# Rescheduling of the attention edge loop: step order and pipeline stages of the transposes, main matmuls and kv products

A Trainium2 kernel in raw Bass, reviewed for correctness before it was run.

## The reference

~~~python
import numpy as np
import jax
import jax.numpy as jnp
def _softmax(x, axis=-1):
    return jax.nn.softmax(x, axis=axis)
def _gelu(x):
    return jax.nn.gelu(x, approximate=True)
def _silu(x):
    return jax.nn.silu(x)
def _sigmoid(x):
    return jax.nn.sigmoid(x)
def _layernorm(x, axis=-1, eps=1e-05):
    m = jnp.mean(x, axis=axis, keepdims=True)
    v = jnp.var(x, axis=axis, keepdims=True)
    return (x - m) / jnp.sqrt(v + eps)
def _scatter_add(tgt, idx, src, axis=0):
    return tgt.at[idx].add(src)
def _segment_sum(src, seg, n):
    return jax.ops.segment_sum(src, seg, n)
kernel_name = 'mk_gnn_resnorm_d4_gnn_r16_85355c'
def setup_inputs(seed: int=0):
    np.random.seed(seed)
    _w = jnp.asarray
    def _rec_inputs():
        import jax
        import jax.numpy as jnp
        _gk = jax.random.key(seed)
        x = -0.0005121 + 1.001 * jax.random.normal(jax.random.fold_in(_gk, 1), (3125, 64), jnp.float32)
        _s = jax.random.randint(jax.random.fold_in(_gk, 2), (50000,), 0, 3125, jnp.int32)
        _d = jax.random.randint(jax.random.fold_in(_gk, 3), (50000,), 0, 3125, jnp.int32)
        _loop = jnp.arange(3125, dtype=jnp.int32)
        src = jnp.concatenate([_s, _d, _loop])
        dst = jnp.concatenate([_d, _s, _loop])
        _o = jnp.argsort(dst, stable=True)
        src = src[_o]
        dst = dst[_o]
        edge_attr_16 = 0.000196303 + 1.00016 * jax.random.normal(jax.random.fold_in(_gk, 11), (103125, 16), jnp.float32)
        edge_attr_64 = 1.36993e-05 + 0.999972 * jax.random.normal(jax.random.fold_in(_gk, 12), (103125, 64), jnp.float32)
        edge_attr_9 = 0.000739051 + 0.999958 * jax.random.normal(jax.random.fold_in(_gk, 13), (103125, 9), jnp.float32)
        return (x, src, dst, edge_attr_16, edge_attr_64, edge_attr_9)
    x, src, dst, edge_attr_16, edge_attr_64, edge_attr_9 = _rec_inputs()
    def _L0_gnn_setup():
        import jax, jax.numpy as jnp
        import numpy as np
        N = 3125
        E = 50000
        IN_NF = 64
        HID = 128
        OUT_NF = 64
        L = 4
        EH = HID // 2
        C = 1.0
        def _w(k, shape):
            return jax.random.normal(k, shape, dtype=jnp.float32) / np.sqrt(shape[-2]).astype(np.float32)
        key = jax.random.key(seed)
        ks = jax.random.split(key, 10)
        h = jax.random.normal(ks[0], (N, IN_NF), dtype=jnp.float32)
        edges = jax.random.randint(ks[1], (2, E), 0, N, dtype=jnp.int32)
        return {'h': h, 'edges': edges, 'W_in': _w(ks[2], (IN_NF, HID)), 'b_in': jnp.zeros((HID,), jnp.float32), 'eW1': _w(ks[3], (L, 2 * HID, EH)), 'eb1': jnp.zeros((L, EH), jnp.float32), 'eW2': _w(ks[4], (L, EH, EH)), 'eb2': jnp.zeros((L, EH), jnp.float32), 'nW1': _w(ks[5], (L, HID + EH, HID)), 'nb1': jnp.zeros((L, HID), jnp.float32), 'nW2': _w(ks[6], (L, HID, HID)), 'nb2': jnp.zeros((L, HID), jnp.float32), 'W_out': _w(ks[7], (HID, OUT_NF)), 'b_out': jnp.zeros((OUT_NF,), jnp.float32)}
    _L0_gnn_all = _L0_gnn_setup()
    _L0_gnn_in = {k: v for k, v in _L0_gnn_all.items() if k in ('W_in', 'b_in', 'eW1', 'eb1', 'eW2', 'eb2', 'nW1', 'nb1', 'nW2', 'nb2', 'W_out', 'b_out')}
    del _L0_gnn_all
    def _L1_gnn_setup():
        import jax, jax.numpy as jnp
        import numpy as np
        N, E = (625, 20000)
        D, S, HE = (64, 9, 64)
        H, DQK, DV = (8, 16, 16)
        OK, OV = (H * DQK, H * DV)
        EPS_BN = 1e-05
        def tensor_product(x_e, sh, w, C):
            acc = sh[:, 0:1] * (x_e @ C[:, 0, :])
            for s in range(1, S):
                acc = acc + sh[:, s:s + 1] * (x_e @ C[:, s, :])
            return acc * w
        def mlp2(x, w1, b1, w2, b2):
            return jax.nn.relu(x @ w1 + b1) @ w2 + b2
        key = jax.random.key(seed)
        ks = jax.random.split(key, 20)
        g = lambda k, shape, fan: jax.random.normal(k, shape, jnp.float32) / np.float32(np.sqrt(fan))
        return {'tfn_features': jax.random.normal(ks[0], (N, D), jnp.float32), 'edge_features': jax.random.normal(ks[1], (E, HE), jnp.float32), 'edge_sh': jax.random.normal(ks[2], (E, S), jnp.float32), 'Wq': g(ks[3], (D, OK), D), 'Cqk': g(ks[4], (D, S, OK), D * S), 'Cv': g(ks[5], (D, S, OV), D * S), 'k_w1': g(ks[6], (HE, HE), HE), 'k_b1': jnp.zeros((HE,), jnp.float32), 'k_w2': g(ks[7], (HE, OK), HE), 'k_b2': jnp.zeros((OK,), jnp.float32), 'v_w1': g(ks[8], (HE, HE), HE), 'v_b1': jnp.zeros((HE,), jnp.float32), 'v_w2': g(ks[9], (HE, OV), HE), 'v_b2': jnp.zeros((OV,), jnp.float32), 'W_out': g(ks[10], (OV, D), OV), 'W_self': g(ks[11], (D, D), D), 'gamma': jnp.ones((D,), jnp.float32), 'beta': jnp.zeros((D,), jnp.float32), 'edge_index': jax.random.randint(ks[12], (2, E), 0, N, dtype=jnp.int32)}
    _L1_gnn_all = _L1_gnn_setup()
    _L1_gnn_in = {k: v for k, v in _L1_gnn_all.items() if k in ('Wq', 'Cqk', 'Cv', 'k_w1', 'k_b1', 'k_w2', 'k_b2', 'v_w1', 'v_b1', 'v_w2', 'v_b2', 'W_out', 'W_self', 'gamma', 'beta')}
    del _L1_gnn_all
    def _L2_gnn_setup():
        import jax, jax.numpy as jnp
        import numpy as np
        N_NODES = 6250
        N_EDGES = 100000
        HIDDEN = 64
        EDGE_DIM = 16
        key = jax.random.key(seed)
        ks = jax.random.split(key, 9)
        x = jax.random.normal(ks[0], (N_NODES, HIDDEN), dtype=jnp.float32)
        edge_index = jax.random.randint(ks[1], (2, N_EDGES), 0, N_NODES, dtype=jnp.int32)
        edge_attr = jax.random.normal(ks[2], (N_EDGES, EDGE_DIM), dtype=jnp.float32)
        s1 = 1.0 / np.sqrt(HIDDEN * 2 + EDGE_DIM)
        s2 = 1.0 / np.sqrt(HIDDEN)
        s3 = 1.0 / np.sqrt(HIDDEN * 2)
        W1 = jax.random.uniform(ks[3], (HIDDEN * 2 + EDGE_DIM, HIDDEN), jnp.float32, -s1, s1)
        b1 = jax.random.uniform(ks[4], (HIDDEN,), jnp.float32, -s1, s1)
        W2 = jax.random.uniform(ks[5], (HIDDEN, HIDDEN), jnp.float32, -s2, s2)
        b2 = jax.random.uniform(ks[6], (HIDDEN,), jnp.float32, -s2, s2)
        W3 = jax.random.uniform(ks[7], (HIDDEN * 2, HIDDEN), jnp.float32, -s3, s3)
        b3 = jax.random.uniform(ks[8], (HIDDEN,), jnp.float32, -s3, s3)
        return {'x': x, 'edge_index': edge_index, 'edge_attr': edge_attr, 'W1': W1, 'b1': b1, 'W2': W2, 'b2': b2, 'W3': W3, 'b3': b3}
    _L2_gnn_all = _L2_gnn_setup()
    _L2_gnn_in = {k: v for k, v in _L2_gnn_all.items() if k in ('W1', 'b1', 'W2', 'b2', 'W3', 'b3')}
    del _L2_gnn_all
    def _L3_gnn_setup():
        import jax, jax.numpy as jnp
        import numpy as np
        N_NODES = 6250
        N_EDGES = 100000
        D_FEAT = 64
        key = jax.random.key(seed)
        k1, k2 = jax.random.split(key)
        x = jax.random.normal(k1, (N_NODES, D_FEAT), dtype=jnp.float32)
        edge_index = jax.random.randint(k2, (2, N_EDGES), 0, N_NODES, dtype=jnp.int64)
        return {'x': x, 'edge_index': edge_index}
    _L3_gnn_all = _L3_gnn_setup()
    _L3_gnn_in = {k: v for k, v in _L3_gnn_all.items() if k in ()}
    del _L3_gnn_all
    return {'x': x, 'src': src, 'dst': dst, 'edge_attr_16': edge_attr_16, 'edge_attr_64': edge_attr_64, 'edge_attr_9': edge_attr_9, 'L0_gnn_W_in': _L0_gnn_in['W_in'], 'L0_gnn_b_in': _L0_gnn_in['b_in'], 'L0_gnn_eW1': _L0_gnn_in['eW1'], 'L0_gnn_eb1': _L0_gnn_in['eb1'], 'L0_gnn_eW2': _L0_gnn_in['eW2'], 'L0_gnn_eb2': _L0_gnn_in['eb2'], 'L0_gnn_nW1': _L0_gnn_in['nW1'], 'L0_gnn_nb1': _L0_gnn_in['nb1'], 'L0_gnn_nW2': _L0_gnn_in['nW2'], 'L0_gnn_nb2': _L0_gnn_in['nb2'], 'L0_gnn_W_out': _L0_gnn_in['W_out'], 'L0_gnn_b_out': _L0_gnn_in['b_out'], 'L1_gnn_Wq': _L1_gnn_in['Wq'], 'L1_gnn_Cqk': _L1_gnn_in['Cqk'], 'L1_gnn_Cv': _L1_gnn_in['Cv'], 'L1_gnn_k_w1': _L1_gnn_in['k_w1'], 'L1_gnn_k_b1': _L1_gnn_in['k_b1'], 'L1_gnn_k_w2': _L1_gnn_in['k_w2'], 'L1_gnn_k_b2': _L1_gnn_in['k_b2'], 'L1_gnn_v_w1': _L1_gnn_in['v_w1'], 'L1_gnn_v_b1': _L1_gnn_in['v_b1'], 'L1_gnn_v_w2': _L1_gnn_in['v_w2'], 'L1_gnn_v_b2': _L1_gnn_in['v_b2'], 'L1_gnn_W_out': _L1_gnn_in['W_out'], 'L1_gnn_W_self': _L1_gnn_in['W_self'], 'L1_gnn_gamma': _L1_gnn_in['gamma'], 'L1_gnn_beta': _L1_gnn_in['beta'], 'L2_gnn_W1': _L2_gnn_in['W1'], 'L2_gnn_b1': _L2_gnn_in['b1'], 'L2_gnn_W2': _L2_gnn_in['W2'], 'L2_gnn_b2': _L2_gnn_in['b2'], 'L2_gnn_W3': _L2_gnn_in['W3'], 'L2_gnn_b3': _L2_gnn_in['b3']}
def reference(x, src, dst, edge_attr_16, edge_attr_64, edge_attr_9, L0_gnn_W_in, L0_gnn_b_in, L0_gnn_eW1, L0_gnn_eb1, L0_gnn_eW2, L0_gnn_eb2, L0_gnn_nW1, L0_gnn_nb1, L0_gnn_nW2, L0_gnn_nb2, L0_gnn_W_out, L0_gnn_b_out, L1_gnn_Wq, L1_gnn_Cqk, L1_gnn_Cv, L1_gnn_k_w1, L1_gnn_k_b1, L1_gnn_k_w2, L1_gnn_k_b2, L1_gnn_v_w1, L1_gnn_v_b1, L1_gnn_v_w2, L1_gnn_v_b2, L1_gnn_W_out, L1_gnn_W_self, L1_gnn_gamma, L1_gnn_beta, L2_gnn_W1, L2_gnn_b1, L2_gnn_W2, L2_gnn_b2, L2_gnn_W3, L2_gnn_b3):
    import jax
    import jax.numpy as jnp
    def _L0_gnn_ref(h, edges, W_in, b_in, eW1, eb1, eW2, eb2, nW1, nb1, nW2, nb2, W_out, b_out):
        import jax, jax.numpy as jnp
        import numpy as np
        N = 3125
        E = 50000
        IN_NF = 64
        HID = 128
        OUT_NF = 64
        L = 4
        EH = HID // 2
        C = 1.0
        def _w(k, shape):
            return jax.random.normal(k, shape, dtype=jnp.float32) / np.sqrt(shape[-2]).astype(np.float32)
        row, col = (edges[0], edges[1])
        h = h @ W_in + b_in
        def layer(hc, p):
            w1, b1, w2, b2, m1, c1, m2, c2 = p
            m = jnp.concatenate([hc[row], hc[col]], axis=1)
            m = jax.nn.silu(m @ w1 + b1)
            m = jax.nn.silu(m @ w2 + b2)
            agg = jax.ops.segment_sum(m, row, num_segments=N) * C
            z = jnp.concatenate([hc, agg], axis=1)
            z = jax.nn.silu(z @ m1 + c1)
            z = z @ m2 + c2
            return (hc + z, None)
        h, _ = jax.lax.scan(layer, h, (eW1, eb1, eW2, eb2, nW1, nb1, nW2, nb2))
        return h @ W_out + b_out
    def _L1_gnn_ref(tfn_features, edge_features, edge_sh, Wq, Cqk, Cv, k_w1, k_b1, k_w2, k_b2, v_w1, v_b1, v_w2, v_b2, W_out, W_self, gamma, beta, edge_index):
        import jax, jax.numpy as jnp
        import numpy as np
        N, E = (625, 20000)
        D, S, HE = (64, 9, 64)
        H, DQK, DV = (8, 16, 16)
        OK, OV = (H * DQK, H * DV)
        EPS_BN = 1e-05
        def tensor_product(x_e, sh, w, C):
            acc = sh[:, 0:1] * (x_e @ C[:, 0, :])
            for s in range(1, S):
                acc = acc + sh[:, s:s + 1] * (x_e @ C[:, s, :])
            return acc * w
        def mlp2(x, w1, b1, w2, b2):
            return jax.nn.relu(x @ w1 + b1) @ w2 + b2
        edge_dst, edge_src = (edge_index[0], edge_index[1])
        n = tfn_features.shape[0]
        q = (tfn_features @ Wq).reshape(n, H, DQK)
        x_dst = tfn_features[edge_dst]
        wk = mlp2(edge_features, k_w1, k_b1, k_w2, k_b2)
        wv = mlp2(edge_features, v_w1, v_b1, v_w2, v_b2)
        k = tensor_product(x_dst, edge_sh, wk, Cqk).reshape(-1, H, DQK)
        v = tensor_product(x_dst, edge_sh, wv, Cv).reshape(-1, H, DV)
        attn = jnp.einsum('ehd,ehd->eh', q[edge_src], k)
        amax = jax.ops.segment_max(attn, edge_src, num_segments=n)
        ex = jnp.exp(attn - amax[edge_src])
        denom = jax.ops.segment_sum(ex, edge_src, num_segments=n)
        alpha = ex / (denom[edge_src] + 1e-16)
        upd = jax.ops.segment_sum(v * alpha[..., None], edge_src, num_segments=n)
        upd = upd.reshape(n, OV) @ W_out
        out = tfn_features @ W_self + upd
        mu = out.mean(axis=0)
        var = out.var(axis=0)
        return (out - mu) * jax.lax.rsqrt(var + EPS_BN) * gamma + beta
    def _L2_gnn_ref(x, edge_index, edge_attr, W1, b1, W2, b2, W3, b3):
        import jax, jax.numpy as jnp
        import numpy as np
        N_NODES = 6250
        N_EDGES = 100000
        HIDDEN = 64
        EDGE_DIM = 16
        src, dst = (edge_index[0], edge_index[1])
        m_in = jnp.concatenate([x[src], x[dst], edge_attr], axis=-1)
        h = jax.nn.silu(m_in @ W1 + b1)
        messages = jax.nn.silu(h @ W2 + b2)
        agg = jax.ops.segment_sum(messages, dst, num_segments=x.shape[0])
        node_in = jnp.concatenate([x, agg], axis=-1)
        return jax.nn.silu(node_in @ W3 + b3)
    def _L3_gnn_ref(x, edge_index):
        import jax, jax.numpy as jnp
        import numpy as np
        N_NODES = 6250
        N_EDGES = 100000
        D_FEAT = 64
        from_, to_ = (edge_index[0], edge_index[1])
        n = x.shape[0]
        deg = jax.ops.segment_sum(jnp.ones_like(to_, dtype=x.dtype), to_, num_segments=n)
        deg_inv = jnp.where(deg > 0, 1.0 / jnp.sqrt(deg), 0.0)
        norm = deg_inv[from_] * deg_inv[to_]
        m_j = norm[:, None] * x[from_]
        out = jax.ops.segment_sum(m_j, to_, num_segments=n)
        return out
    edge_index = jnp.stack([src, dst])
    x = _layernorm(x + _L0_gnn_ref(x, edge_index, L0_gnn_W_in, L0_gnn_b_in, L0_gnn_eW1, L0_gnn_eb1, L0_gnn_eW2, L0_gnn_eb2, L0_gnn_nW1, L0_gnn_nb1, L0_gnn_nW2, L0_gnn_nb2, L0_gnn_W_out, L0_gnn_b_out), axis=-1)
    x = _layernorm(x + _L1_gnn_ref(x, edge_attr_64, edge_attr_9, L1_gnn_Wq, L1_gnn_Cqk, L1_gnn_Cv, L1_gnn_k_w1, L1_gnn_k_b1, L1_gnn_k_w2, L1_gnn_k_b2, L1_gnn_v_w1, L1_gnn_v_b1, L1_gnn_v_w2, L1_gnn_v_b2, L1_gnn_W_out, L1_gnn_W_self, L1_gnn_gamma, L1_gnn_beta, edge_index), axis=-1)
    x = _layernorm(x + _L2_gnn_ref(x, edge_index, edge_attr_16, L2_gnn_W1, L2_gnn_b1, L2_gnn_W2, L2_gnn_b2, L2_gnn_W3, L2_gnn_b3), axis=-1)
    x = _layernorm(x + _L3_gnn_ref(x, edge_index), axis=-1)
    return x
_drawn_inputs = setup_inputs
def setup_inputs(seed=0):
    import zlib
    import numpy as np
    out = dict(_drawn_inputs(seed))
    spreads = {'L0_gnn_b_in': (0.0, 0.1),
     'L0_gnn_eb1': (0.0, 0.1),
     'L0_gnn_eb2': (0.0, 0.1),
     'L0_gnn_nb1': (0.0, 0.499),
     'L0_gnn_nb2': (0.0, 0.368),
     'L0_gnn_b_out': (0.0, 0.8),
     'L1_gnn_k_b1': (0.0, 0.1),
     'L1_gnn_k_b2': (0.0, 0.1),
     'L1_gnn_v_b1': (0.0, 0.1),
     'L1_gnn_v_b2': (0.0, 0.1),
     'L1_gnn_gamma': (1.0, 0.2),
     'L1_gnn_beta': (0.0, 0.1)}
    factors = {}
    for name, (base, spread) in spreads.items():
        noise = np.random.default_rng([zlib.crc32(name.encode()), seed]).standard_normal(out[name].shape)
        drawn = base * np.exp(spread * noise) if base else spread * noise
        out[name] = jnp.asarray(drawn.astype(out[name].dtype))
    for name, factor in factors.items():
        out[name] = (out[name] * factor).astype(out[name].dtype)
    return out
~~~

## The kernel before

This version passed the check below.

Parts that the change does not touch are left out, as marked.

~~~python
from contextlib import ExitStack
import concourse.bass as bass
from concourse import mybir
ALU = mybir.AluOpType
ACT = mybir.ActivationFunctionType
AX = mybir.AxisListType
F32 = mybir.dt.float32
BF16 = mybir.dt.bfloat16
I32 = mybir.dt.int32
P = 128
N = 3125
NE = 103125
NB = -(-N // P)
NPAD = NB * P
GT = 4
GE = GT * P
G = (NE + NB * (GE - 1)) // GE
G += G % 2
T = G * GT
SLOTS = T * P
EC = -(-NE // P)
ETAIL = NE - (P - 1) * EC
SC = 13
assert EC % SC == 0
D = 64
HID = 128
LAYERS = 4
CH = 5
CHN = CH * P
HALF = CHN // 2
BIG = 1.0e30
REC = 4
NOKEY = 255
class Engines:
    def __init__(self, nc, ctx):
        self.nc, self.ctx = nc, ctx
        self.eng = {"pe": nc.tensor, "dve": nc.vector, "act": nc.scalar, "pool": nc.gpsimd, "sp": nc.sync}
        self.sem, self.count = {}, {}
        for n in ("pe", "dve", "act", "pool"):
            self.semaphore(n)
    def semaphore(self, name):
        if name not in self.sem:
            self.sem[name] = self.ctx.enter_context(self.nc.semaphore("s_" + name))
            self.count[name] = 0
        return self.sem[name]
class Phase:
    def __init__(self, n, unroll=1, lead=None):
        self.n, self.unroll, self.steps, self.lead, self.late = n, unroll, [], lead, ()
    def step(self, eng, name, waits, fn, stage=0, dma=0, apart=False):
        self.steps.append((eng, name, waits.split(), fn, stage, dma, apart))
    def counts(self):
        turns = self.n + max(s[4] for s in self.steps)
# ... lines 53 to 61 left out
    def emit(self, E, base):
# ... lines 63 to 70 left out
        for key in self.counts():
            E.semaphore(key)
        def turn(t, j0, static):
            for eng, name, waits, fn, stage, dma, apart in self.steps:
                e = E.eng[eng]
                if static and not 0 <= t - stage < self.n:
# ... lines 77 to 100 left out
                for key, v in need.items():
# ... lines 102 to 106 left out
                    else:
                        e.wait_ge(E.sem[key], base[key] + v[1] * (16 * v[0]))
                        if eng == "sp":
                            e.nop(nofuse=True)
                if apart and need:
                    e.nop(nofuse=True)
                jb = (j0 - stage) % U
# ... lines 114 to 146 left out
def run(E, phase):
    for key in phase.counts():
        E.semaphore(key)
    phase.emit(E, E.count)
    finish(E, phase, E.count)
def run_layers(E, phases, n):
    total = {}
    for ph in phases:
        for key, c in ph.counts().items():
            E.semaphore(key)
# ... lines 157 to 166 left out
def build(nc, x_in, src_in, dst_in, ea16, ea64, ea9, L0_W_in, L0_b_in, L0_eW1, L0_eb1, L0_eW2, L0_eb2, L0_nW1,
# ... lines 168 to 170 left out
    with ExitStack() as ctx:
        E = Engines(nc, ctx)
        def sb(name, shape, dt=F32):
            return ctx.enter_context(nc.sbuf_tensor(name, shape, dt))
        def dram(name, shape, dt=F32):
            return nc.dram_tensor(name, shape, dt, kind="Internal").ap()
        PS = ctx.enter_context(nc.psum_tensor("psum", [P, 8 * 512], F32))
        bank = [PS[:, b * 512:(b + 1) * 512] for b in range(8)]
        pe, dve, act, pool, sp = nc.tensor, nc.vector, nc.scalar, nc.gpsimd, nc.sync
        def rows(ap):
            return ap.partition_broadcast(P)
# ... lines 182 to 215 left out
        A, S = 16, 9
        H, HD = 8, 16
        OKV = 2 * H * HD
        FW = A + S
# ... lines 220 to 222 left out
        def concat(i, j):
            yield act.dma_start(feat[:, 0:A], ea16)
            yield act.dma_start(feat[:, A:FW], ea9)
        cat.step("act", "concat", "", concat, dma=2)
        cat.late = ("concat",)
        run(E, cat)
# ... lines 229 to 237 left out
        with ExitStack() as pre:
            def tmp(name, shape, dt=F32):
                return pre.enter_context(nc.sbuf_tensor(name, shape, dt))
# ... lines 241 to 261 left out
            EW = -(-NE // (2 * (EC // SC) * P))
# ... lines 263 to 272 left out
            EH = EW * P // 2
# ... lines 274 to 282 left out
            def factor_steps(ph, base):
                def edges(table, i):
                    return table[bass.ds(base + i * (EW * P), EW * P), :].rearrange("(p t) f -> p (t f)", t=EW)
                def second(i, j):
                    for t in range(EW):
                        o = PS[:, 4 * 512 + t * OKV:4 * 512 + (t + 1) * OKV]
                        pe.matmul(o, onesb[:], kvb2[:], start=True, stop=False)
                        ins = pe.matmul(o, ehid[:, t * P:(t + 1) * P], kvw2[:], start=False, stop=True)
                    return ins
                def turn(i, j):
                    for t in range(EW):
                        ins = pe.transpose(PS[0:D, t * P:(t + 1) * P], ein[j][:, t * D:(t + 1) * D], ident[:])
                    return ins
                def first_(i, j):
# ... lines 297 to 300 left out
                ph.step("pe", "e_second", "e_relu e_out@1", second, stage=2)
                ph.step("act", "e_out", "e_second e_store@2", lambda i, j: act.copy(
                    eo[j][:], PS[:, 4 * 512:4 * 512 + EW * OKV]), stage=2)
                ph.step("pe", "e_turn", "e_load e_turnT@1", turn, stage=1, apart=True)
                ph.step("act", "e_turnT", "e_turn e_first@1", lambda i, j: act.copy(einT[:], PS[0:D, 0:EW * P]), stage=1)
                ph.step("pe", "e_first", "e_turnT e_relu@1", first_, stage=1)
                ph.step("act", "e_relu", "e_first e_second@1", lambda i, j: act.activation(
                    ehid[:].rearrange("p (k n) -> p k n", k=2),
                    PS[:, 2 * 512:4 * 512].rearrange("p (k n) -> p k n", k=2)[:, :, 0:EH], ACT.Relu, bias=kvb1[:, 0:1]), stage=1)
                ph.step("sp", "e_store", "e_out", lambda i, j: [sp.dma_start(edges(wtab, i), eo[j][:])], dma=1, stage=2)
            ld = Phase(1)
# ... lines 312 to 420 left out
        def transpose_nodes(src_t, dst_t):
            t = Phase(NB // CH)
            t.step("dve", "copy", "turn@1", lambda i, j: dve.tensor_copy(
                xc[:], src_t[:, bass.ds(i * CH, CH), :].rearrange("p b f -> p (b f)")))
            def turn(i, j):
                for b in range(CH):
                    ins = pe.transpose(PS[0:D, b * P:(b + 1) * P], xc[:, b * D:(b + 1) * D], ident[:])
                return ins
            t.step("pe", "turn", "copy out@1", turn, apart=True)
            t.step("act", "out", "turn", lambda i, j: act.copy(dst_t[:, bass.ds(i * CHN, CHN)], PS[0:D, 0:CHN]))
            run(E, t)
        def layernorm(t, extra=None):
# ... lines 433 to 440 left out
            n.step("dve", "var", "sumsq", lambda i, j: dve.tensor_scalar(stat2[:], stat2[:], 1.0 / D, 1e-5, ALU.mult, ALU.add))
            n.step("act", "sd", "var", lambda i, j: act.activation(stat2[:], stat2[:], ACT.Sqrt))
            n.step("dve", "inv", "sd", lambda i, j: dve.reciprocal(stat2[:], stat2[:]))
            n.step("dve", "scale", "inv", lambda i, j: dve.tensor_tensor(t[:], t[:], inv, ALU.mult))
# ... lines 445 to 455 left out
        W = 2 * GT
# ... lines 457 to 478 left out
        def add_messages(ph, tb, src_bank, waits):
            def add(i, j, h):
                b = dve.value_load(tb["blk"][0:1, bass.ds(i * 2 + h, 1)], min_val=0, max_val=NB - 1)
                a = aggT[:, bass.ds(b * P, P)]
                return dve.tensor_tensor(a, a, bank[src_bank][0:D, h * P:(h + 1) * P], ALU.add)
            ph.step("dve", "add0", waits + " add1@1", lambda i, j: add(i, j, 0), stage=3, apart=True)
            ph.step("dve", "add1", "add0", lambda i, j: add(i, j, 1), stage=3, apart=True)
        tb = tables["s"]
        hT = sb("hT", [HID, NPAD])
# ... lines 488 to 513 left out
        def halves(lo):
            return PS[:, lo * 512:(lo + 2) * 512].rearrange("p (k n) -> p k n", k=2)[:, :, 0:HALF]
        ph = Phase(NB // CH)
        def h_in(i, j):
# ... lines 518 to 520 left out
        ph.step("pe", "win", "bias@1", h_in)
        ph.step("act", "bias", "win", lambda i, j: act.activation(
            hT[:, bass.ds(i * CHN, CHN)].rearrange("p (k n) -> p k n", k=2), halves(0), ACT.Identity, bias=b_in[:, 0:1]))
        run(E, ph)
# ... lines 525 to 542 left out
        def prod(i, j):
            for b in range(CH):
                ins = pe.matmul(PS[:, b * P:(b + 1) * P], hcur[:, b * P:(b + 1) * P], w1[:].rearrange("p k f -> p (k f)"),
                                start=True, stop=True)
            return ins
        nt.step("pe", "prod", "hcur qst@1 ptab@1", prod)
        prod_out = PS[:, 0:CHN].rearrange("p (b k f) -> p b k f", b=CH, k=2)
        nt.step("dve", "ptab", "prod", lambda i, j: dve.tensor_tensor(
            ptab[:, bass.ds(i * CH * D, CH * D)].rearrange("p (b f) -> p b f", f=D), prod_out[:, :, 0, :],
            b1[:].unsqueeze(1).broadcast_to([P, CH, D]), ALU.add))
        nt.step("act", "qst", "ptab store@1", lambda i, j: act.copy(qst[:], prod_out[:, :, 1, :]))
        nt.step("sp", "store", "qst", lambda i, j: [sp.dma_start(
            xr[bass.ds(i * CHN, CHN), :].rearrange("(b p) f -> p b f", p=P), qst[:])], dma=1)
# ... lines 556 to 579 left out
        def mlp_steps(ph, tb, local_step, feature_steps=None):
            fetch_steps(ph, tb, xr, "pre")
            ph.step("pe", "turn", "pre silu1@1", turn_pairs, stage=2, apart=True)
            ph.step("act", "silu1", "turn second@1", lambda i, j: act.activation(h1[:], bank[1][:, :], ACT.Silu), stage=2)
            edge_oh(ph, tb, 3)
            node_oh(ph)
# ... lines 586 to 589 left out
            ph.step("pe", "second", "silu1 silu2@1", second, stage=2)
            ph.step("act", "silu2", "second sum@2", lambda i, j: act.activation(msg[j][:], bank[2][:, :], ACT.Silu), stage=2)
            add_messages(ph, tb, 3, "sum")
            ph.step("dve", "pre", "local rows turn@2", lambda i, j: dve.tensor_tensor(
                pre_s[j][:], bank[0][:, :], gx[j][:, :, :].rearrange("p t f -> p (t f)"), ALU.add), stage=1)
        eg = Phase(G // 2, unroll=2)
        mlp_steps(eg, tb, lambda ph: ph.step("pe", "local", "oht pre@1", gather_local(tb, ptab, D, bank[0]), stage=1, apart=True))
        up = Phase(NB // CH)
        def z1(i, j):
# ... lines 599 to 607 left out
        up.step("pe", "z1", "silu@1", z1)
        up.step("act", "silu", "z1 z2@1", lambda i, j: act.activation(
            z1T[:].rearrange("p (k n) -> p k n", k=2), halves(0), ACT.Silu, bias=c1[:, 0:1]))
        up.step("pe", "z2", "silu h@1", z2)
# ... lines 612 to 634 left out
        AP = 32
        SD = S * D
        KC = -(-SD // P)
        AW = H * (HD + 1) + 1
# ... lines 639 to 642 left out
        def t1(name, shape, dt=F32):
            return ctx1.enter_context(nc.sbuf_tensor(name, shape, dt))
        wq = t1("wq", [D, H * HD])
        cw = t1("cw", [P, KC, OKV])
        wo1 = t1("wo1", [P, D])
        wself = t1("wself", [D, D])
# ... lines 649 to 678 left out
            rowno[0:96, 0:1], None, ALU.is_equal))
        ld.step("sp", "weights", "", weights1, dma=1 + 2 * S + 4 + 1)
        run(E, ld)
        ph = Phase(NB // CH)
        ph.step("dve", "xcc", "prod@1", lambda i, j: dve.tensor_copy(xcc[:], xT[:, bass.ds(i * CHN, CHN)]))
        def q_prod(i, j):
            for b in range(CH):
                ins = pe.matmul(PS[:, b * P:(b + 1) * P], xcc[:, b * P:(b + 1) * P], wq[:], start=True, stop=True)
            return ins
        ph.step("pe", "prod", "xcc out@1", q_prod)
        ph.step("act", "out", "prod", lambda i, j: act.copy(qtab[:, bass.ds(i * CHN, CHN)], PS[:, 0:CHN]))
        run(E, ph)
        loop1 = ExitStack()
        def t2(name, shape, dt=F32):
            return loop1.enter_context(nc.sbuf_tensor(name, shape, dt))
        gi1 = [t2(f"gi1{j}", [P, GT], I32) for j in range(2)]
        ei1 = [t2(f"ei1{j}", [P, GT], I32) for j in range(2)]
        gf = [t2(f"gf{j}", [P, GT, AP]) for j in range(2)]
        wkv = [t2(f"wkv{j}", [P, GT, OKV]) for j in range(2)]
        xa = [t2(f"xa{j}", [P, GT, SD]) for j in range(2)]
        oht1 = [t2(f"oht1{j}", [P, GE]) for j in range(2)]
        away = [t2(f"away{j}", [P, GE], BF16) for j in range(2)]
        xt = [t2(f"xt{k}", [P, KC * P]) for k in range(2)]
        kv = [t2(f"kv{j}", [P, GT, OKV]) for j in range(2)]
        qk = t2("qk", [P, H * HD])
        att = [t2(f"att{j}", [P, GT * H]) for j in range(2)]
        rest = t2("rest", [P, GT * H])
        parts = t2("parts", [P, 3 * GT * H], BF16)
        attT = t2("attT", [3 * GT * H, P], BF16)
        tmax = t2("tmax", [P, H, GT + 1])
        newm = t2("newm", [P, H])
        drop = t2("drop", [P, H])
        ex = t2("ex", [P, GT * H])
        msg1 = t2("amsg", [P, GT, AW])
        settle(E, ["concat"], E.count)
        c = Phase(1)
        c.step("dve", "onecol", "", lambda i, j: dve.memset(msg1[:], 1.0))
        for j_ in range(2):
            c.step("dve", f"gap{j_}", "", lambda i, j, j_=j_: dve.memset(gf[j_][:], 0.0))
        run(E, c)
        at = Phase(G, unroll=2)
        at.step("sp", "keys", "oht@2", lambda i, j: [sp.dma_start(
            kr[j][:, 0:GE], tb["keyrow"][bass.ds(i * GE, GE)].partition_broadcast(P))], dma=1)
        at.step("dve", "gi", "rows@2", lambda i, j: dve.tensor_copy(gi1[j][:], tb["gidx"][:, bass.ds(i * GT, GT)]))
        at.step("dve", "ei", "rows@2 wrows@2", lambda i, j: dve.tensor_copy(ei1[j][:], eid[:, bass.ds(i * GT, GT)]))
        at.step("pool", "go", "gi ei outer3@2 keepf@2", lambda i, j: pool.nop(nofuse=True))
        def fetch1(i, j):
            for t in range(GT):
                yield pool.indirect_dma_start(gx[j][:, t, :], None, xr, bass.IndirectOffsetOnAxis(ap=gi1[j][:, t:t + 1], axis=0))
                yield pool.indirect_dma_start(gf[j][:, t, 0:FW], None, feat, bass.IndirectOffsetOnAxis(ap=ei1[j][:, t:t + 1], axis=0))
        at.step("pool", "rows", "", fetch1, dma=2 * GT)
        at.step("pool", "wgo", "kv3@2", lambda i, j: pool.nop(nofuse=True), stage=1)
        at.step("pool", "wrows", "", lambda i, j: [pool.indirect_dma_start(
            wkv[j][:, t, :], None, wtab, bass.IndirectOffsetOnAxis(ap=ei1[j][:, t:t + 1], axis=0)) for t in range(GT)],
            stage=1, dma=GT)
        def q_local(i, j):
            b = pe.value_load(tb["blk"][0:1, bass.ds(i, 1)], min_val=0, max_val=NB - 1)
            for t in range(GT):
                ins = pe.matmul(bank[5][:, t * P:(t + 1) * P], oht1[j][:, t * P:(t + 1) * P],
                                qtab[:, bass.ds(b * P, P)], start=True, stop=True)
            return ins
        def outer(t):
            return lambda i, j: dve.tensor_tensor(
                xa[j][:, t, :].rearrange("p (s d) -> p s d", d=D),
                gx[j][:, t, :].unsqueeze(1).broadcast_to([P, S, D]),
                gf[j][:, t, A:FW].unsqueeze(2).broadcast_to([P, S, D]), ALU.mult)
        def turn1(t):
            def f(i, j):
                for k in range(KC):
                    n_ = min(P, SD - k * P)
                    ins = pe.transpose(PS[0:n_, k * P:(k + 1) * P], xa[j][:, t, k * P:k * P + n_], ident[:])
                return ins
            return f
        def main1(t):
            def f(i, j):
                for k in range(KC):
                    n_ = min(P, SD - k * P)
                    ins = pe.matmul(bank[2 + t % 2][:, 0:OKV], xt[t % 2][0:n_, k * P:(k + 1) * P], cw[0:n_, k, :],
                                    start=k == 0, stop=k == KC - 1)
                return ins
            return f
        def around(t, name, back):
            return f"{name}{t - back}" if t >= back else f"{name}{t - back + GT}@1"
        def outer_step(t):
            at.step("dve", f"outer{t}", f"rows turn{t}@2", outer(t), stage=1)
        def turn_steps(t):
            at.step("pe", f"turn{t}", f"outer{t} {around(t, 'xt', 1)}", turn1(t), stage=2, apart=True)
            at.step("act", f"xtl{t}", f"turn{t} {around(t, 'main', 2)}", lambda i, j: act.copy(
                xt[t % 2][0:SD % P, (KC - 1) * P:KC * P], PS[0:SD % P, (KC - 1) * P:KC * P]), stage=2)
            at.step("act", f"xt{t}", f"turn{t} {around(t, 'main', 2)}",
                    lambda i, j: act.copy(xt[t % 2][:, 0:(KC - 1) * P], PS[:, 0:(KC - 1) * P]), stage=2)
        def main_steps(t):
            at.step("pe", f"main{t}", f"xt{t} {around(t, 'kv', 2)}", main1(t), stage=2)
        def kv_steps(t):
            at.step("dve", f"kv{t}", f"main{t} wrows msg@2", lambda i, j: dve.tensor_tensor(
                kv[j][:, t, :], bank[2 + t % 2][:, 0:OKV], wkv[j][:, t, :], ALU.mult), stage=2)
            at.step("dve", f"qk{t}", f"kv{t} qloc {around(t, 'att', 1)}", lambda i, j: dve.tensor_tensor(
                qk[:], kv[j][:, t, 0:H * HD], bank[5][:, t * P:(t + 1) * P], ALU.mult), stage=2)
            at.step("dve", f"att{t}", f"qk{t} less@2", lambda i, j: dve.tensor_reduce(
                att[j][:, t * H:(t + 1) * H], qk[:].rearrange("p (h d) -> p h d", d=HD), AX.X, ALU.add), stage=2)
        def split_steps():
            n_ = GT * H
            at.step("dve", "hi", "att3 attr@1", lambda i, j: dve.tensor_copy(parts[:, 0:n_], att[j][:]), stage=3)
            at.step("dve", "rest1", "hi", lambda i, j: dve.tensor_tensor(rest[:], att[j][:], parts[:, 0:n_], ALU.subtract), stage=3)
            at.step("dve", "mid", "rest1", lambda i, j: dve.tensor_copy(parts[:, n_:2 * n_], rest[:]), stage=3)
            at.step("dve", "lo", "mid", lambda i, j: dve.tensor_tensor(parts[:, 2 * n_:3 * n_], rest[:], parts[:, n_:2 * n_], ALU.subtract), stage=3)
        def max_tile(t):
            for half in range(2):
                def spread(i, j, half=half):
                    b = bank[6 + half]
                    pe.matmul(b[:, :], identb[:], away[j][:, t * P:(t + 1) * P].unsqueeze(1).broadcast_to([P, H // 2, P]),
                              start=True, stop=True)
                    for h in range(H // 2):
                        r = t * H + half * (H // 2) + h
                        ins = pe.matmul(b[:, h * P:(h + 1) * P], pick[:, r * P:(r + 1) * P], attT[:], start=False, stop=True,
                                        skip_group_check=True)
                    return ins
                before_ = f"tmax{t - 1}{half}" if t else ("attT" if half == 0 else "add@1")
                at.step("pe", f"spread{t}{half}", f"attT away {before_}", spread, stage=3)
                at.step("dve", f"tmax{t}{half}", f"spread{t}{half} newm@1", lambda i, j, half=half: dve.tensor_reduce(
                    tmax[:, half * (H // 2):(half + 1) * (H // 2), t], bank[6 + half][:, :].rearrange("p (h e) -> p h e", e=P),
                    AX.X, ALU.max), stage=3)
        def my_block(eng, i):
            return eng.value_load(tb["blk"][0:1, bass.ds(i, 1)], min_val=0, max_val=NB - 1)
        def old_max(i, j):
            return dve.tensor_copy(tmax[:, :, GT], mx[:, bass.ds(my_block(dve, i) * H, H)])
        def keep_max(i, j):
            return dve.tensor_copy(mx[:, bass.ds(my_block(dve, i) * H, H)], newm[:])
        def shift(i, j):
            for t in range(GT):
                ins = pe.matmul(bank[6][:, t * H:(t + 1) * H], oht1[j][:, t * P:(t + 1) * P], newm[:], start=True, stop=True)
            return ins
        def sum1(i, j):
            for t in range(GT):
                ins = pe.matmul(bank[7][:, 0:AW], oh[:, t, :], msg1[:, t, :], start=t == 0, stop=t == GT - 1)
            return ins
        def rescale(i, j):
            a = acc[:, bass.ds(my_block(dve, i) * AW, AW - 1)].rearrange("p (h d) -> p h d", h=H)
            return dve.tensor_tensor(a, a, drop[:].unsqueeze(2).broadcast_to([P, H, HD + 1]), ALU.mult)
        def add1(i, j):
            a = acc[:, bass.ds(my_block(dve, i) * AW, AW)]
            return dve.tensor_tensor(a, a, bank[7][:, 0:AW], ALU.add)
        split_steps()
        at.step("dve", "oht", "keys qloc@2 shift@2", lambda i, j: dve.tensor_scalar(
            oht1[j][:], kr[j][:, 0:GE], lane[:, 0:1], None, ALU.is_equal), stage=2)
        at.step("dve", "oh", "sum@1", lambda i, j: dve.tensor_tensor(
            oh[:, 0:GT, :], node_iota[:].unsqueeze(1).broadcast_to([P, GT, P]),
            tb["key"][:, bass.ds(i * GT, GT)].unsqueeze(2).broadcast_to([P, GT, P]), ALU.is_equal), stage=4)
        turn_steps(0)
        at.step("dve", "away", "oht", lambda i, j: dve.tensor_scalar(
            away[j][:], oht1[j][:], 1.0, BIG, ALU.subtract, ALU.mult), stage=2)
        main_steps(0)
        turn_steps(1)
        at.step("pe", "attr", "lo attT@1 less@1", lambda i, j: pe.transpose(
            bank[6].bitcast(BF16)[0:3 * GT * H, 0:P], parts[:], identb[:]), stage=3, apart=True)
        at.step("act", "attT", "attr spread31@1", lambda i, j: act.copy(attT[:], bank[6].bitcast(BF16)[0:3 * GT * H, 0:P]), stage=3)
        at.step("pe", "qloc", "oht att3@1", q_local, stage=2, apart=True)
        at.step("pe", "sum", "msg exs oh", sum1, stage=4)
        at.step("dve", "resc", "dropx add@1", rescale, stage=4, apart=True)
        at.step("dve", "add", "resc sum", add1, stage=4, apart=True)
        max_tile(0)
        outer_step(0)
        main_steps(1)
        kv_steps(0)
        turn_steps(2)
        max_tile(1)
        outer_step(1)
        main_steps(2)
        kv_steps(1)
        turn_steps(3)
        max_tile(2)
        outer_step(2)
        at.step("sp", "keepf", "rows", lambda i, j: [sp.dma_start(
            slot_feat[:, bass.ds(i * (GT * AP), GT * AP)].rearrange("p (t f) -> p t f", f=AP), gf[j][:, :, :])], dma=1, stage=1)
        outer_step(3)
        max_tile(3)
        main_steps(3)
        at.step("dve", "oldm", "newm@1 keepm@1", old_max, stage=3, apart=True)
        at.step("dve", "newm", "oldm tmax30 tmax31 shift@1", lambda i, j: dve.tensor_reduce(newm[:], tmax[:], AX.X, ALU.max), stage=3)
        at.step("dve", "keepm", "newm", keep_max, stage=3, apart=True)
        at.step("dve", "dropd", "newm dropx@1 resc@1", lambda i, j: dve.tensor_tensor(drop[:], tmax[:, :, GT], newm[:], ALU.subtract), stage=3)
        at.step("act", "dropx", "dropd", lambda i, j: act.activation(drop[:], drop[:], ACT.Exp), stage=3)
        kv_steps(2)
        at.step("pe", "shift", "newm tmax30", shift, stage=3)
        at.step("dve", "less", "shift exp@1 msg@1", lambda i, j: dve.tensor_tensor(ex[:], att[j][:], bank[6][:, 0:GT * H], ALU.subtract), stage=3)
        at.step("act", "exp", "less", lambda i, j: act.activation(ex[:], ex[:], ACT.Exp), stage=3)
        ex_b = ex[:].rearrange("p (t h) -> p t h", h=H)
        def messages(i, j, t):
            return dve.tensor_tensor(
                msg1[:, t, 0:H * (HD + 1)].rearrange("p (h d) -> p h d", h=H)[:, :, 0:HD],
                kv[j][:, t, H * HD:OKV].rearrange("p (h d) -> p h d", h=H),
                ex_b[:, t, :].unsqueeze(2).broadcast_to([P, H, HD]), ALU.mult)
        for t in range(GT):
            at.step("dve", "msg" if t == GT - 1 else f"msg_{t}", "exp sum@1", lambda i, j, t=t: messages(i, j, t), stage=3)
        at.step("dve", "exs", "exp sum@1", lambda i, j: dve.tensor_copy(
            msg1[:, :, 0:H * (HD + 1)].rearrange("p t (h d) -> p t h d", h=H)[:, :, :, HD], ex_b), stage=3)
        kv_steps(3)
        run(E, at)
        loop1.close()
        att_o = t1("att_o", [P, NB, D])
        den = t1("den", [P, CH * H])
        upd, updT = hcur, z1T
        av = acc[:].rearrange("p (b w) -> p b w", w=AW)
        ph = Phase(1)
        ph.step("dve", "deg", "", lambda i, j: dve.tensor_copy(deg[:], av[:, :, AW - 1]))
        run(E, ph)
        def chunk_acc(i):
            return acc[:, bass.ds(i * CH * AW, CH * AW)].rearrange("p (b w) -> p b w", w=AW)[:, :, 0:AW - 1].rearrange(
                "p b (h d) -> p b h d", h=H)
        ph = Phase(NB // CH)
        ph.step("dve", "den", "upd@1", lambda i, j: dve.tensor_scalar(
            den[:].rearrange("p (b h) -> p b h", h=H), chunk_acc(i)[:, :, :, HD], 1e-16, None, ALU.add))
        ph.step("dve", "inv", "den", lambda i, j: dve.reciprocal(den[:], den[:]))
        for b in range(CH):
            ph.step("dve", "upd" if b == CH - 1 else f"upd{b}", "inv turn@1", lambda i, j, b=b: dve.tensor_tensor(
                upd[:, b * P:(b + 1) * P].rearrange("p (h d) -> p h d", h=H), chunk_acc(i)[:, b, :, 0:HD],
                den[:, b * H:(b + 1) * H].unsqueeze(2).broadcast_to([P, H, HD]), ALU.mult))
        ph.step("dve", "xcc", "prod@1", lambda i, j: dve.tensor_copy(xcc[:], xT[:, bass.ds(i * CHN, CHN)]))
        def turn_upd(i, j):
            for b in range(CH):
                ins = pe.transpose(PS[:, b * P:(b + 1) * P], upd[:, b * P:(b + 1) * P], ident[:])
            return ins
        ph.step("pe", "turn", "upd updT@1", turn_upd, apart=True)
        ph.step("act", "updT", "turn prod@1", lambda i, j: act.copy(updT[:], PS[:, 0:CHN]))
        def o_prod(i, j):
            for b in range(CH):
                o = bank[2][:, b * D:(b + 1) * D]
                pe.matmul(o, updT[:, b * P:(b + 1) * P], wo1[:], start=True, stop=False)
                ins = pe.matmul(o, xcc[:, b * P:(b + 1) * P], wself[:], start=False, stop=True)
            return ins
        ph.step("pe", "prod", "updT xcc out@1", o_prod)
        ph.step("dve", "out", "prod", lambda i, j: dve.tensor_copy(
            att_o[:, bass.ds(i * CH, CH), :], bank[2][:, 0:CH * D].rearrange("p (b f) -> p b f", f=D)))
        run(E, ph)
        part = t1("part", [P, D])
        mu = t1("mu", [P, D])
        ph = Phase(1)
        across = [P, NB, D]
        by_f = "p b f -> p f b"
        ph.step("dve", "sum", "", lambda i, j: dve.tensor_reduce(part[:], att_o[:].rearrange(by_f), AX.X, ALU.add))
        ph.step("pe", "all", "sum", lambda i, j: pe.matmul(bank[0][:, 0:D], ones[:], part[:], start=True, stop=True))
        ph.step("dve", "mu", "all", lambda i, j: dve.tensor_scalar(mu[:], bank[0][:, 0:D], 1.0 / N, None, ALU.mult))
        ph.step("dve", "center", "mu", lambda i, j: dve.tensor_tensor(
            att_o[:], att_o[:], mu[:].unsqueeze(1).broadcast_to(across), ALU.subtract))
        ph.step("dve", "mask", "center", lambda i, j: dve.tensor_scalar(
            att_o[:, NB - 1, :], att_o[:, NB - 1, :], real[:, 0:1], None, ALU.mult))
        ph.step("dve", "square", "mask", lambda i, j: dve.tensor_tensor(sq[:], att_o[:], att_o[:], ALU.mult))
        ph.step("dve", "sumsq", "square", lambda i, j: dve.tensor_reduce(part[:], sq[:].rearrange(by_f), AX.X, ALU.add))
        ph.step("pe", "allsq", "sumsq", lambda i, j: pe.matmul(bank[1][:, 0:D], ones[:], part[:], start=True, stop=True))
        ph.step("dve", "var", "allsq", lambda i, j: dve.tensor_scalar(part[:], bank[1][:, 0:D], 1.0 / N, 1e-5, ALU.mult, ALU.add))
        ph.step("act", "sd", "var", lambda i, j: act.activation(part[:], part[:], ACT.Sqrt))
        ph.step("dve", "inv", "sd", lambda i, j: dve.reciprocal(part[:], part[:]))
        ph.step("dve", "gain", "inv", lambda i, j: dve.tensor_tensor(part[:], part[:], gamma[:], ALU.mult))
        ph.step("dve", "scale", "gain", lambda i, j: dve.tensor_tensor(
            att_o[:], att_o[:], part[:].unsqueeze(1).broadcast_to(across), ALU.mult))
        ph.step("dve", "beta", "scale", lambda i, j: dve.tensor_tensor(
            att_o[:], att_o[:], beta[:].unsqueeze(1).broadcast_to(across), ALU.add))
        ph.step("dve", "res", "beta", lambda i, j: dve.tensor_tensor(xn[:], xn[:], att_o[:], ALU.add))
        run(E, ph)
        layernorm(xn)
        ctx1.close()
        transpose_nodes(xn, xT)
        w1n = sb("w1n", [D, 2, D])
        w1e = sb("w1e", [P, 4 * D])
        w3a = sb("w3a", [D, D])
        w3b = sb("w3b", [D, D])
        b3 = sb("b3", [P, D])
        xcd = sb("xcd", [D, CHN])
        agc = sb("agc", [D, CHN])
        fe = [sb(f"fe{j}", [P, W, AP]) for j in range(2)]
        feT = sb("feT", [P, 2 * P])
        def weights2(i, j):
            yield sp.dma_start(w1n[:, 1, :], L2_W1[0:D, :])
            yield sp.dma_start(w1n[:, 0, :], L2_W1[D:2 * D, :])
            for k in range(4):
                yield sp.dma_start(w1e[k * AP:k * AP + A, k * D:(k + 1) * D], L2_W1[2 * D:2 * D + A, :])
            yield sp.dma_start(b1[:], rows(L2_b1))
            for k in range(2):
                yield sp.dma_start(w2[k * D:(k + 1) * D, k * D:(k + 1) * D], L2_W2)
            yield sp.dma_start(b2r[:], L2_b2.partition_broadcast(3))
            yield sp.dma_start(w3a[:], L2_W3[0:D, :])
            yield sp.dma_start(w3b[:], L2_W3[D:2 * D, :])
# ... lines 961 to 969 left out
        def prod2(i, j):
            for b in range(CH):
                ins = pe.matmul(PS[:, b * P:(b + 1) * P], xcd[:, b * P:(b + 1) * P], w1n[:].rearrange("p k f -> p (k f)"),
                                start=True, stop=True)
            return ins
        nt.step("pe", "prod", "xcd qst@1 ptab@1", prod2)
        nt.step("dve", "ptab", "prod", lambda i, j: dve.tensor_tensor(
            ptab[:, bass.ds(i * CH * D, CH * D)].rearrange("p (b f) -> p b f", f=D), prod_out[:, :, 0, :],
            b1[:].unsqueeze(1).broadcast_to([P, CH, D]), ALU.add))
        nt.step("act", "qst", "ptab store@1", lambda i, j: act.copy(qst[:], prod_out[:, :, 1, :]))
        nt.step("sp", "store", "qst", lambda i, j: [sp.dma_start(
            xr[bass.ds(i * CHN, CHN), :].rearrange("(b p) f -> p b f", p=P), qst[:])], dma=1)
# ... lines 982 to 996 left out
        def feature_steps(ph):
            ph.step("sp", "feat", "turne@2", lambda i, j: [sp.dma_start(
                fe[j][:].rearrange("p t f -> p (t f)"), slot_feat[:, bass.ds(i * (W * AP), W * AP)])], dma=1)
            ph.step("pe", "turne", "feat feT@1", turn_edge, stage=1, apart=True)
            ph.step("act", "feT", "turne local@1", lambda i, j: act.copy(feT[:], bank[4][:, 0:2 * P]), stage=1)
        eg2 = Phase(G // 2, unroll=2)
        mlp_steps(eg2, tb, lambda ph: ph.step("pe", "local", "oht feT pre@1", local2, stage=1, apart=True), feature_steps)
        run(E, eg2)
        ph = Phase(NB // CH)
# ... lines 1006 to 1014 left out
        ph.step("dve", "bias", "prod silu@1 add@1", lambda i, j: dve.tensor_tensor(
            qst[:], bank[0][:, 0:CH * D].rearrange("p (b f) -> p b f", f=D), b3[:].unsqueeze(1).broadcast_to([P, CH, D]), ALU.add))
        ph.step("act", "silu", "bias", lambda i, j: act.activation(qst[:], qst[:], ACT.Silu))
        def x_plus(i, j):
            s_ = xn[:, bass.ds(i * CH, CH), :]
# ... lines 1020 to 1030 left out
        ph.step("dve", "least", "", lambda i, j: dve.tensor_scalar(dinv[:], deg[:], 1.0, None, ALU.max))
        ph.step("act", "root", "least", lambda i, j: act.activation(dinv[:], dinv[:], ACT.Sqrt))
        ph.step("dve", "inv", "root", lambda i, j: dve.reciprocal(dinv[:], dinv[:]))
        ph.step("dve", "dinv", "inv some", lambda i, j: dve.tensor_tensor(dinv[:], dinv[:], some[:], ALU.mult))
# ... lines 1035 to 1055 left out
        eg3.step("pe", "sum", "oh rows add1@1", sum3, stage=1)
        eg3.step("dve", "add0", "sum add1@1", lambda i, j: add3(i, j, 0), stage=1, apart=True)
        eg3.step("dve", "add1", "add0", lambda i, j: add3(i, j, 1), stage=1, apart=True)
        run(E, eg3)
        ph = Phase(1)
# ... lines 1061 to 1070 left out
IN = ["x", "src", "dst", "edge_attr_16", "edge_attr_64", "edge_attr_9",
# ... lines 1072 to 1076 left out
def kernel(**inputs):
# ... lines 1078 to 1082 left out
    for name in IN:
        a = np.ascontiguousarray(inputs[name])
        arrays["in_" + name] = a
        args.append(nc.dram_tensor("in_" + name, a.shape, mybir.dt.from_np(a.dtype), kind="ExternalInput").ap())
    args.append(nc.dram_tensor("out_0", (N, D), F32, kind="ExternalOutput").ap())
# ... lines 1088 to 1091 left out
~~~

## The change

The attention loop over edge groups is software-pipelined, and the change reorders its steps so that PE, ACT and DVE wait less on each other. The first feature tile's transpose and PSUM copies move to the end of the turn, one pipeline stage earlier, so that `main0` finds its operand ready when the next turn begins. The `main` and `kv` steps of the other tiles move forward between the max tiles, and `kv3` no longer trails the message products. The arithmetic and the buffers stay as they were.

~~~diff
--- before.py
+++ after.py
@@ -760,14 +760,14 @@
         def around(t, name, back):
             return f"{name}{t - back}" if t >= back else f"{name}{t - back + GT}@1"
         def outer_step(t):
             at.step("dve", f"outer{t}", f"rows turn{t}@2", outer(t), stage=1)
-        def turn_steps(t):
+        def turn_steps(t, stage=2):
             at.step("pe", f"turn{t}", f"outer{t} {around(t, 'xt', 1)}", turn1(t), stage=2, apart=True)
             at.step("act", f"xtl{t}", f"turn{t} {around(t, 'main', 2)}", lambda i, j: act.copy(
-                xt[t % 2][0:SD % P, (KC - 1) * P:KC * P], PS[0:SD % P, (KC - 1) * P:KC * P]), stage=2)
+                xt[t % 2][0:SD % P, (KC - 1) * P:KC * P], PS[0:SD % P, (KC - 1) * P:KC * P]), stage=stage)
             at.step("act", f"xt{t}", f"turn{t} {around(t, 'main', 2)}",
-                    lambda i, j: act.copy(xt[t % 2][:, 0:(KC - 1) * P], PS[:, 0:(KC - 1) * P]), stage=2)
+                    lambda i, j: act.copy(xt[t % 2][:, 0:(KC - 1) * P], PS[:, 0:(KC - 1) * P]), stage=stage)
         def main_steps(t):
             at.step("pe", f"main{t}", f"xt{t} {around(t, 'kv', 2)}", main1(t), stage=2)
         def kv_steps(t):
             at.step("dve", f"kv{t}", f"main{t} wrows msg@2", lambda i, j: dve.tensor_tensor(
@@ -823,44 +823,45 @@
             oht1[j][:], kr[j][:, 0:GE], lane[:, 0:1], None, ALU.is_equal), stage=2)
         at.step("dve", "oh", "sum@1", lambda i, j: dve.tensor_tensor(
             oh[:, 0:GT, :], node_iota[:].unsqueeze(1).broadcast_to([P, GT, P]),
             tb["key"][:, bass.ds(i * GT, GT)].unsqueeze(2).broadcast_to([P, GT, P]), ALU.is_equal), stage=4)
-        turn_steps(0)
         at.step("dve", "away", "oht", lambda i, j: dve.tensor_scalar(
             away[j][:], oht1[j][:], 1.0, BIG, ALU.subtract, ALU.mult), stage=2)
         main_steps(0)
         turn_steps(1)
+        main_steps(1)
         at.step("pe", "attr", "lo attT@1 less@1", lambda i, j: pe.transpose(
             bank[6].bitcast(BF16)[0:3 * GT * H, 0:P], parts[:], identb[:]), stage=3, apart=True)
         at.step("act", "attT", "attr spread31@1", lambda i, j: act.copy(attT[:], bank[6].bitcast(BF16)[0:3 * GT * H, 0:P]), stage=3)
         at.step("pe", "qloc", "oht att3@1", q_local, stage=2, apart=True)
+        kv_steps(0)
         at.step("pe", "sum", "msg exs oh", sum1, stage=4)
         at.step("dve", "resc", "dropx add@1", rescale, stage=4, apart=True)
         at.step("dve", "add", "resc sum", add1, stage=4, apart=True)
+        turn_steps(2)
         max_tile(0)
         outer_step(0)
-        main_steps(1)
-        kv_steps(0)
-        turn_steps(2)
+        kv_steps(1)
+        main_steps(2)
         max_tile(1)
         outer_step(1)
-        main_steps(2)
-        kv_steps(1)
         turn_steps(3)
         max_tile(2)
         outer_step(2)
         at.step("sp", "keepf", "rows", lambda i, j: [sp.dma_start(
             slot_feat[:, bass.ds(i * (GT * AP), GT * AP)].rearrange("p (t f) -> p t f", f=AP), gf[j][:, :, :])], dma=1, stage=1)
+        turn_steps(0, 1)
         outer_step(3)
         max_tile(3)
+        at.step("dve", "oldm", "newm@1 keepm@1", old_max, stage=3, apart=True)
         main_steps(3)
-        at.step("dve", "oldm", "newm@1 keepm@1", old_max, stage=3, apart=True)
         at.step("dve", "newm", "oldm tmax30 tmax31 shift@1", lambda i, j: dve.tensor_reduce(newm[:], tmax[:], AX.X, ALU.max), stage=3)
         at.step("dve", "keepm", "newm", keep_max, stage=3, apart=True)
         at.step("dve", "dropd", "newm dropx@1 resc@1", lambda i, j: dve.tensor_tensor(drop[:], tmax[:, :, GT], newm[:], ALU.subtract), stage=3)
         at.step("act", "dropx", "dropd", lambda i, j: act.activation(drop[:], drop[:], ACT.Exp), stage=3)
         kv_steps(2)
         at.step("pe", "shift", "newm tmax30", shift, stage=3)
+        kv_steps(3)
         at.step("dve", "less", "shift exp@1 msg@1", lambda i, j: dve.tensor_tensor(ex[:], att[j][:], bank[6][:, 0:GT * H], ALU.subtract), stage=3)
         at.step("act", "exp", "less", lambda i, j: act.activation(ex[:], ex[:], ACT.Exp), stage=3)
         ex_b = ex[:].rearrange("p (t h) -> p t h", h=H)
         def messages(i, j, t):
@@ -871,9 +872,8 @@
         for t in range(GT):
             at.step("dve", "msg" if t == GT - 1 else f"msg_{t}", "exp sum@1", lambda i, j, t=t: messages(i, j, t), stage=3)
         at.step("dve", "exs", "exp sum@1", lambda i, j: dve.tensor_copy(
             msg1[:, :, 0:H * (HD + 1)].rearrange("p t (h d) -> p t h d", h=H)[:, :, :, HD], ex_b), stage=3)
-        kv_steps(3)
         run(E, at)
         loop1.close()
         att_o = t1("att_o", [P, NB, D])
         den = t1("den", [P, CH * H])
~~~

## The check

The check is the build for the chip, then a run in the instruction-level simulator with its race detector on. The run must end, and the outputs must be finite and agree with the reference within bounds. The ways it can end:

A. it passes
B. a data race: two accesses to the same memory (SBUF, PSUM or DRAM) that nothing orders, a PSUM bank conflict among them
C. a semaphore race: a wait that different increments can meet, or an increment or clear that is not ordered with a wait and can change what the wait sees
D. deadlock or hang: instructions wait on each other for ever, whether the build finds the cycle, the simulator stops, or the run times out
E. NaN or inf turns up in an output or on the way
F. wrong values: finite, but they differ from the reference by more than the check allows
G. a read of memory that was never written or still holds another tile's data, or an access out of bounds
H. the build refuses the kernel: no space, an operand or instruction that the hardware rules do not allow, or a check of the builder such as low-precision accumulation
I. the chip stops the program with an error

## The review, before the run

**Stage model.** A step with stage s handles item T−s in turn T, and `@k` means k items back. Existing waits fit this. For example, `keys` (stage 0) waits on `oht@2` (stage 2), which falls in the same turn. A wait on a later list position is therefore legal, provided the target does not depend back on the waiter.

**Least trusted place: `turn_steps(0, 1)`.** The helper gained a `stage` parameter. Only the two ACT copies, `xtl{t}` and `xt{t}`, use it. The PE step still reads `turn1(t), stage=2, apart=True`. After the change the stages for tile 0 are:
- `outer0`: DVE, stage 1.
- `turn0`: PE, stage 2, now late in the turn.
- `xtl0`, `xt0`: ACT, stage 1, late in the turn.
- `main0`: PE, stage 2, the first tile matmul in the turn.

Trace item 0:
- Turn 1, ACT: `xtl0` for item 0 waits on `turn0` for item 0. That PE step belongs to turn 2. `main2@1` refers to item −1 and does not matter.
- Turn 2, PE: the stage-3 and stage-4 steps are still inactive, so the first active PE step is `main0` for item 0. It waits on `xt0` for item 0.
- ACT has not passed `xtl0`, and `xt0` comes after it.
- `turn0` for item 0 comes much later in PE's turn 2, after `turn3` and `max_tile(2)`.

The cycle is `main0(0)` → `xt0(0)` → `turn0(0)` → `main0(0)`, where the last edge is PE program order. The Trainium skill's PSUM page says that ScalarE is strict FIFO and that matmuls start in program order. A transpose is itself a matmul, so PE cannot reach `turn0` past the waiting `main0`.

In general, `xt0(i)` sits in ACT turn i+1 and waits for PE turn i+2. `main0(i)` stands ahead of `turn0(i)` in that PE turn. The cycle therefore exists for every item and closes at the first one. DVE then stops at `kv0`, which needs `main0`. Pool and SP stop once their two buffers are full.

The lines that turn waits into semaphore numbers are left out. A count per item, as the visible waits imply, gives a value PE never reaches. If those lines instead assert that no target lies in a later turn, the build would stop. If they weakened the wait, ACT would copy an older item's transpose, giving a race or wrong values.

**The rest of the reorder, taken alone:**
- `xt` has two slots. `xt2` waits `main0`, `xt3` waits `main1`, and `xt0` waits `main2@1`, which is listed earlier in the turn. Safe.
- Banks 0–1 hold the transposes (KC·128 = 640 columns). Each `turn` waits on the previous `xt`, and ACT order puts `xtl` before `xt`. Safe.
- Banks 2–3: `main{t}` waits on the `kv` two tiles back, and `kv{t}` waits on `main{t}`. The new order main0, main1, kv0, kv1, main2 keeps this.
- Bank 5: `qloc` waits `att3@1`, and `qk` waits `qloc`. `kv_steps(0)` now follows `qloc`. Safe.
- Banks 6–7: `attr`, `spread`, `tmax`, `shift`, `sum` and `add` keep their waits and relative order.
- `kv3` before `less`: `main3` precedes `shift` on PE, so DVE waiting for `main3` creates no cycle. `att3` still waits `less@2`, and `kv3` still waits `msg@2`.
- `oldm` moving ahead of `main3` swaps steps of different engines and changes neither queue.
- `xa` has two slots. `outer0` still waits `turn0@2`, which lies one turn back even at stage 2.
- Shapes, dtypes, allocations and arithmetic are unchanged, so no new rule violation, bounds fault or NaN source appears.

No conflicting access runs before the block. In turns 0 and 1 loads, index copies, the `outer` products and the `keepf` store proceed, under unchanged waits.

Chances: A 3%, B 3%, C 1%, D 86%, E 0.5%, F 2.5%, G 1%, H 2.5%, I 0.5%.

Forecast: D.

## The result

The version deadlocked.

~~~text
DeadlockException: Deadlock detected!
simulate(): machine quiescent with 27 timeline(s) still parked — deadlock:
  core 0 I-5734: parked on SemWait { wait: SyncWait { sync_type: semaphore, id: 100, ant_name: Some("s_pe"), wait_mode: sem_ge_imm, wait_value: Some(2405), wait_reg: None }, receive_overhead_ns: 8 }
  core 0 I-5736: parked on DeviceAcquire { device: Engine { engine: Activation, component: WAIT_STAGE }, role: OTHER, parts: DeviceParts { mask: 65535, mode: 0 } }
  core 0 I-5758: parked on DeviceAcquire { device: Engine { engine: Activation, component: WAIT_STAGE }, role: OTHER, parts: DeviceParts { mask: 65535, mode: 0 } }
  core 0 I-5850: parked on DeviceAcquire { device: Engine { engine: PE, component: WAIT_STAGE }, role: OTHER, parts: DeviceParts { mask: 65535, mode: 0 } }
  core 0 I-5850: parked on SemWait { wait: SyncWait { sync_type: semaphore, id: 102, ant_name: Some("s_act"), wait_mode: sem_ge_imm, wait_value: Some(1393), wait_reg: None }, receive_overhead_ns: 29 }
  core 0 I-5851: parked on DeviceAcquire { device: Engine { engine: PE, component: WAIT_STAGE }, role: OTHER, parts: DeviceParts { mask: 65535, mode: 0 } }
  core 0 I-5852: parked on DeviceAcquire { device: Engine { engine: PE, component: WAIT_STAGE }, role: OTHER, parts: DeviceParts { mask: 65535, mode: 0 } }
  core 0 I-5853: parked on DeviceAcquire { device: Engine { engine: PE, component: WAIT_STAGE }, role: OTHER, parts: DeviceParts { mask: 65535, mode: 0 } }
  core 0 I-5854: parked on DeviceAcquire { device: Engine { engine: PE, component: WAIT_STAGE }, role: OTHER, parts: DeviceParts { mask: 65535, mode: 0 } }
  core 0 I-5857: parked on DeviceAcquire { device: Engine { engine: PE, component: WAIT_STAGE }, role: OTHER, parts: DeviceParts { mask: 65535, mode: 0 } }
  core 0 I-5899: parked on SemWait { wait: SyncWait { sync_type: semaphore, id: 100, ant_name: Some("s_pe"), wait_mode: sem_ge_imm, wait_value: Some(2390), wait_reg: None }, receive_overhead_ns: 11 }
  core 0 I-6055: parked on SemWait { wait: SyncWait { sync_type: semaphore, id: 101, ant_name: Some("s_dve"), wait_mode: sem_ge_imm, wait_value: Some(3712), wait_reg: None }, receive_overhead_ns: 0 }
  core 0 I-6064: parked on SemWait { wait: SyncWait { sync_type: semaphore, id: 101, ant_name: Some("s_dve"), wait_mode: sem_ge_imm, wait_value: Some(3707), wait_reg: None }, receive_overhead_ns: 8 }
  Core 0: PE waits for ACT, ACT waits for PE.
  The program has branches, so an instruction said to be still to come may never run.
[cut]
~~~

## The repair

A later version passed the same check. Against the failing version:

~~~diff
--- before.py
+++ after.py
@@ -756,19 +756,19 @@
                     ins = pe.matmul(bank[2 + t % 2][:, 0:OKV], xt[t % 2][0:n_, k * P:(k + 1) * P], cw[0:n_, k, :],
                                     start=k == 0, stop=k == KC - 1)
                 return ins
             return f
         def around(t, name, back):
             return f"{name}{t - back}" if t >= back else f"{name}{t - back + GT}@1"
         def outer_step(t):
             at.step("dve", f"outer{t}", f"rows turn{t}@2", outer(t), stage=1)
         def turn_steps(t, stage=2):
-            at.step("pe", f"turn{t}", f"outer{t} {around(t, 'xt', 1)}", turn1(t), stage=2, apart=True)
+            at.step("pe", f"turn{t}", f"outer{t} {around(t, 'xt', 1)}", turn1(t), stage=stage, apart=True)
             at.step("act", f"xtl{t}", f"turn{t} {around(t, 'main', 2)}", lambda i, j: act.copy(
                 xt[t % 2][0:SD % P, (KC - 1) * P:KC * P], PS[0:SD % P, (KC - 1) * P:KC * P]), stage=stage)
             at.step("act", f"xt{t}", f"turn{t} {around(t, 'main', 2)}",
                     lambda i, j: act.copy(xt[t % 2][:, 0:(KC - 1) * P], PS[:, 0:(KC - 1) * P]), stage=stage)
         def main_steps(t):
             at.step("pe", f"main{t}", f"xt{t} {around(t, 'kv', 2)}", main1(t), stage=2)
         def kv_steps(t):
             at.step("dve", f"kv{t}", f"main{t} wrows msg@2", lambda i, j: dve.tensor_tensor(
                 kv[j][:, t, :], bank[2 + t % 2][:, 0:OKV], wkv[j][:, t, :], ALU.mult), stage=2)
~~~

## Why

**The fault.** The new helper is `def turn_steps(t, stage=2):`. It passes `stage` to the two ACT copies `xtl{t}` and `xt{t}`, but the PE step still ends in `turn1(t), stage=2, apart=True`. The call `turn_steps(0, 1)` therefore puts the copies of tile 0 one turn before the transpose they copy.

**Code order.** A step of stage s handles item T−s in turn T.
- ACT, turn i+1: `xtl0` of item i, then `xt0` of item i.
- PE, turn i+2: `main0` of item i is the first PE step in the list. `turn0` of item i is listed much later, after `turn_steps(3)` and `max_tile(2)`.

**Who waits for whom.**
- `xtl0` of item i waits on `turn0` of item i, which PE issues only in turn i+2.
- PE comes to `main0` of item i first, and that waits on `xt0` of item i.
- `xt0` is queued on ACT behind `xtl0`.

ACT thus waits for a PE step that stands behind PE's own wait on ACT. The pattern holds for every item, so it closes at item 0, with ACT in turn 1 and PE in turn 2.

**The tool's numbers.** The report says "PE waits for ACT, ACT waits for PE." The list has 20 PE steps per turn: four `turn`, four `main`, `attr`, `qloc`, `sum`, eight `spread` and `shift`. In the new order `main0` is 1st and `turn0` is 16th.

If every step adds one in every turn, idle stages included, the two differ by 15. The waits on `s_pe` are for 2405 and 2390, a difference of 15. This fits 2405 as `turn0`, which ACT wants, and 2390 as `main0`, which `kv0` wants on DVE. Counting only the steps active in turn 2 would give a difference of 7.

The wait for `s_act` 1393 is printed with I-5850, which is also parked on PE's wait stage, and fits `main0` waiting for `xt0`.

The `s_dve` waits for 3712 and 3707 are 5 apart. Among the DVE steps `ei` is 2nd and `oht` is 7th, so these fit `go` on Pool and `keys` on SP, waiting for a DVE turn that never starts. They are consequences of the cycle.

**The repair.** The one changed line is the PE step, now `turn1(t), stage=stage, apart=True`. Tiles 1 to 3 take the default 2 and stay as they were.

For tile 0, `turn0` of item i now runs late in turn i+1, after `outer0` of that item in list order, and before the copies. `main0` of item i waits on an `xt0` that ACT has in its previous turn, and that `xt0` needs no PE step behind `main0`. The transpose's other wait, `xt3@1`, is on an ACT step listed earlier in the same turn.

This removes the cycle at its cause; no wait is dropped or weakened.

The later version keeps every other part of the reorder and passes. So moving `main1` and `main2`, the `kv` steps and `oldm` did not by itself cause a deadlock. The late place of `turn_steps(0, 1)` passed with all three of its steps at stage 1, and deadlocked with the transpose left at stage 2. With all three at stage 2 in that place, `main0` would still precede its own transpose in one turn (not run).

**Not settled.** The semaphore arithmetic is in lines left out, so the counting of idle stages is inferred from the difference of 15. The base values are not shown, so the absolute turn comes from the trace above and not from the numbers. The report does not name the engine of every parked wait.

## On a chip

It would hang on a chip too. The Trainium skill's page "TensorE: Matmul & The Clock Gate" says that matmuls start in program order, that only weight loads are pulled ahead, and that ScalarE is strict FIFO, so neither engine can get past its wait. That rests on the skill page and the step order in the code; no chip run is shown.

## The review in hindsight

The review was right, in the letter and in the cause. The deciding step was to compare the stage of each of the three steps in the helper, quoting that PE "still reads `turn1(t), stage=2, apart=True`", and then to set the steps of item 0 in the order of each engine's queue. That gave the cycle `main0(0)` → `xt0(0)` → `turn0(0)` → `main0(0)`, which the report's line "PE waits for ACT, ACT waits for PE." and the difference of 15 on `s_pe` support. The review also cleared the remaining reorder, and the passing version, which keeps it, bears that out.

One side remark is right but incomplete: "Pool and SP stop once their two buffers are full." For SP it holds, since `keys` waits on `oht@2`. Pool's `go` also waits on `gi` and `ei` of its own item, and the printed `s_dve` waits fit `ei` and `oht`. On that reading the printed value is the one for the next index copy. The buffer wait of that `go`, `outer3@2`, is unmet as well, because `outer3` of item 1 stands behind `kv0` in DVE's turn 2. The forecast does not depend on this.

## What to carry to other kernels

When a producer and its consumers move to another pipeline stage together, check that every step of the group takes the new stage. A helper that gained a parameter should be read at each place where the old constant stood. Then write out, for the first item, each engine's steps turn by turn, and look for a wait on a step that stands behind the waiter's own dependent in another in-order queue. Differences between the awaited semaphore values, set against the position of steps in a turn, help to name the steps in a deadlock report.
